# A change to a kernel

A Trainium2 kernel in raw Bass. Each change is traced through the code before it is run; then its result is given, and at the end why.

## The inputs

From the reference program:

~~~python
kernel_name = 'mk_adaln_attn_ffn_d1_seqx_r4_f1e08c'
~~~

The reference program's inputs, by name, type and shape:

~~~text
x: float32 [32, 64, 1024]
itok_B_0_15: int32 [32]
itok_B_0_7: int32 [32]
itok_B_2182_4065: int32 [32]
_lenS: int32 [32]
L0_cond_weights: float32 [16, 64, 64]
L0_attn_scales_q: float32 [8, 4096]
L0_attn_scales_k: float32 [8, 1024]
L0_attn_scales_v: float32 [8, 1024]
L0_attn_scales_o: float32 [32, 1024]
L0_attn_qw_q: int32 [1024, 4096]
L0_attn_qw_k: int32 [1024, 1024]
L0_attn_qw_v: int32 [1024, 1024]
L0_attn_qw_o: int32 [4096, 1024]
L0_cond2_W_sess: float32 [8, 64, 128]
L0_cond2_b_sess: float32 [8, 128]
L0_cond2_W2: float32 [128, 64]
L0_cond2_b2: float32 [64]
L0_ffn_W_base: float32 [1024, 1024]
L0_ffn_b_base: float32 [1024]
L0_ffn_W_router: float32 [8, 1024]
L0_ffn_A: float32 [8, 16, 1024]
L0_ffn_B: float32 [8, 1024, 16]
~~~

## The kernel

This version passes the check below. Parts that the changes do not touch are left out, as marked.

~~~python
import math
from contextlib import ExitStack
import concourse.bass as bass
from concourse import mybir
B, SEQ, H = 32, 64, 1024
TOK = B * SEQ
HD, NH, NKV = 128, 32, 8
REP = NH // NKV
HID, NEXP, RANK = 128, 8, 16
P = 128
KT = H // P
CH = 512
NC = TOK // CH
# ... lines 14 to 21 stand in the diff
ROPED = [u for u in UNITS if u != "v"]
WO_PIECES = 2 * REP
QKV_PIECES = 2 * NU
# ... lines 25 to 31 stand in the diff
P_UP = 2.0 ** 14
TINY = 2.0 ** -100
EXPONENT = 0x7F800000
# ... lines 35 to 37 left out
def build(nc, x, cond_rep, ids_rep, seq_rep, len_rep, cond_w, s_q, s_q_cols, s_k, s_v, s_o, q_q, q_k, q_v, q_o,
# ... lines 39 to 45 left out
    with ctx:
        def sb(name, shape, dt):
            return ctx.enter_context(nc.sbuf_tensor(name, shape, dt))
# ... lines 49 to 52 left out
        y = sb("y", [P, NT, H], f32)
        hid = sb("hid", [P, 2, KT, TOK], f16)
        QKV_END = 2 * KT * P * NU
        INT_END = QKV_END + KT * P * NI
        ACC_END = INT_END + 2 * CH * NI
        wts = sb("wts", [P, ACC_END + 2 * REP * H], f16)
        w_qkv = wts[:, 0:QKV_END].rearrange("p (u l k n) -> p u l k n", u=NU, l=2, k=KT)
        w_int = wts[:, QKV_END:INT_END].rearrange("p (u k n) -> p u k n", u=NI, k=KT)
        acc = wts[:, INT_END:ACC_END].bitcast(f32).rearrange("p (u n) -> p u n", u=NI)
        w_out = wts[:, ACC_END:].rearrange("p (h l n) -> p h l n", h=REP, l=2)
        int_stage = sb("int_stage", [P, CH], i32)
        int_raw = sb("int_raw", [P, NI * KT], f32)
        int_scale = sb("int_scale", [P, NI * KT], f32)
        work = sb("work", [P, 5632], f32)
# ... lines 67 to 71 left out
        qb = sb("qb", [P, 2, 2, CB, 2, SEQ], f16)
        kb = sb("kb", [P, 2, CH], f16)
        vb = sb("vb", [P, 2, CT, HD], f16)
        pp = sb("pp", [P, 2, CH], f16)
        pt = sb("pt", [P, 2, CT, P], f16)
        cb = sb("cb", [P, 2, REP, CH], f16)
        rmax = sb("rmax", [P, 2, CB], f32)
        rsum = sb("rsum", [P, 2, CB], f32)
        rinv = sb("rinv", [P, 2, CB], f32)
        cos_t = sb("cos_t", [P, SEQ], f32)
        sin_t = sb("sin_t", [P, SEQ], f32)
        mask_t = sb("mask_t", [P, SEQ], f32)
        id16 = sb("id16", [P, P], f16)
        small = sb("small", [P, 512], f32)
        misc = sb("misc", [P, 640], f32)
        stat = sb("stat", [P, 17 + WB_STATS], f32)
# ... lines 88 to 94 stand in the diff
        raw = hid[:, :, :, :].bitcast(f32).rearrange("p l k t -> p (l k t)")
        wc = cb[:, :, :, :].bitcast(f32).rearrange("p a h c -> p (a h c)").rearrange("p (i d) -> p i d", i=NT)
        tile_buf = [small[:, 0:CH], misc[:, 0:CH]]
        pj = [pb("pj0"), pb("pj1")]
        sa, sbk, ex = pb("sa"), pb("sbk"), pb("ex")
# ... lines 100 to 106 stand in the diff
                   stat_w stat_x stat_c2 stat_wb stat_x1 top_w top_x top_c2 top_wb top_x1
                   scal w_scales_ready h_scale_ready scales_ready
                   cond_done cond_hi cond_split
                   dq_scaled dq_hi w_ready int_in int_ready int_raw_in int_scaled kt_done kt_read added acc_read
                   proj_done proj_read rope_sum rope_hi qk_ready v_hi
                   scores_done masked rowmaxed shifted exps summed inverted probs probs_hi probs_split
                   tp_done pt_copied pv_done ctx_hi ctx_split o_done y_added wb_read
                   wsess_in masks_made wsess_masked onehot_made bias_done bias_ready c2_in small_split small_hi
                   h2_scale_ready wb_scale_ready x1_maxed hid_done gelu_done h2_hi h2_split src_done src_biased src_ready
# ... lines 116 to 118 left out
        S = {n: sem(n) for n in names.split()}
# ... lines 120 to 163 left out
        bias_t = small[:, 473:505]
# ... lines 165 to 174 left out
        def col(n, k=1):
            return sc[:, n:n + k]
        UNIT_SCALE = {u: col(S4 + {"k": 1, "v": 2}.get(u, 0)) for u in UNITS}
        def roped_index(j):
            return sum(1 for u in UNITS[:j] if u != "v")
        lg_bank = tp[:, :, :, :].bitcast(f32).rearrange("p l t n -> p (l t n)")
        base_bank = [cx[0], cx[1], sa, ex]
        gate_bank = [sbk, pj[0]]
        h_bank = [[cx[0], cx[1]], [pj[0], pj[1]]]
# ... lines 184 to 190 left out
        def w_out_piece(n, part):
            half, h = n // REP, n % REP
# ... lines 193 to 201 left out
        def tiles_at(t):
            return range(TILE_STARTS[t], TILE_STARTS[t + 1])
# ... lines 204 to 212 left out
        def load_cond(queue, i, odd, c):
            s = queue.value_load(cidx[0:1, ds(i * 2 + odd, 1)], min_val=0, max_val=15)
            queue.dma_start(wc[SEQ * odd:SEQ * (odd + 1), ds(i, 1), SEQ * odd:SEQ * (odd + 1)],
                            cond_w[ds(s, 1), :, :].rearrange("a c d -> c a d")).then_inc(wc_in[c], 16)
        @block.sync
        def _(sp):
# ... lines 219 to 224 left out
            sp.sem_inc(S["o_done"], YT)
            sp.sem_inc(S["y_added"], YT)
# ... lines 227 to 241 left out
            def load_piece(g, z):
                slot = z % 2
                if isinstance(g, int):
                    if PIECES * g + z >= 2:
                        sp.wait_ge(S["dq_scaled"], PIECES * g + z - 1)
                else:
                    sp.wait_ge(S["dq_scaled"], g * PIECES + (z - 1))
                if z < QKV_PIECES:
                    u, half = UNITS[z // 2], z % 2
                    qw, s = {"k": (q_k, s_k), "v": (q_v, s_v)}.get(u, (q_q, s_q))
                    col = g * HD if u in ("k", "v") else g * (REP * HD) + u * HD
# ... lines 253 to 258 left out
                else:
                    half, h = (z - QKV_PIECES) // REP, (z - QKV_PIECES) % REP
                    src = q_o[ds(g * (REP * HD) + h * HD, HD), half * 512:half * 512 + 512]
                    scale = s_o[ds(g * REP + h, 1), half * 512:half * 512 + 512].rearrange("a n -> (a n)").partition_broadcast(P)
                    sp.dma_start(stage[:, slot, 0, :].bitcast(i32), src).then_inc(staged[slot], 16)
                    sp.dma_start(stage[:, slot, 1, :], scale).then_inc(staged[slot], 16)
            def load_int(g, p):
                rows, at = 4 * P * (p % 2), g * (REP * HD) + (REP - NI + p // 2) * HD
                if not isinstance(g, int) or p:
                    sp.wait_ge(S["int_ready"], INT_PIECES * g + p)
                sp.dma_start(int_stage[:, :].rearrange("p (k n) -> p k n", k=4),
                             q_q[rows:rows + 4 * P, ds(at, HD)].rearrange("(k p) n -> p k n", p=P)).then_inc(S["int_in"], 16)
            def load_int_scales(g):
                at = g * HD
                if not isinstance(g, int):
# ... lines 274 to 277 left out
            for c in range(NC):
                with sp.Fori(CT * c, CT * (c + 1)) as i:
# ... lines 280 to 284 left out
                if c == 0:
# ... lines 286 to 288 left out
                    load_int(0, 0)
            for dst, src in ((cos_t, rope_cos), (sin_t, rope_sin), (mask_t, neg_mask), (id16, ident16)):
                sp.dma_start(dst[:, :], src).then_inc(S["consts_in"], 16)
            load_int(0, 1)
# ... lines 293 to 305 stand in the diff
                if k >= 2:
                    sp.wait_ge(S["wb_read"], k - 1)
                sp.dma_start(w32[:, k % 2, :], w_base_t[P * (k // 2):P * (k // 2 + 1), CH * (k % 2):CH * (k % 2 + 1)]).then_inc(wb_in[k % 2], 16)
            with sp.Fori(0, NT) as i:
                for odd in range(2):
                    s = sp.value_load(sidx[0:1, ds(i * 2 + odd, 1)], min_val=0, max_val=7)
                    sp.dma_start(ws[SEQ * odd:SEQ * (odd + 1), ds(i, 1), :],
                                 w_sess[ds(s, 1), :, :].rearrange("a c d -> c a d")).then_inc(S["wsess_in"], 16)
            sp.wait_ge(S["qk_ready"], len(ROPED) * NKV * NC)
            for dst, src in ((b2_t, b2.partition_broadcast(P)), (w2_t, w2), (bs_t, b_sess), (ids_t, ids_rep),
                             (len_t, len_rep), (seq_t, seq_rep), (row_t, row_of), (tt_t, t_of), (tri_t, tri),
                             (id32, ident32), (wr_t, w_router_t.rearrange("(k p) e -> p k e", p=P))):
                sp.dma_start(dst, src).then_inc(S["c2_in"], 16)
# ... lines 319 to 324 left out
            sp.wait_ge(S["probs_split"], 2 + 2 * NKV * NC)
            for z in range(WB_PIECES + A_PIECES):
                if z >= 2:
                    sp.wait_ge(S["wf_split"], z - 1)
                dst = wstage[:, z % 2, :]
                if z < A_PIECES:
                    dst = dst.rearrange("p (k n) -> p k n", k=4)
# ... lines 332 to 335 left out
                sp.dma_start(dst, src).then_inc(wf_in[z % 2], 16)
                if z == 1:
                    sp.wait_ge(S["o_done"], YT + YT * NKV * NC)
                    sp.dma_start(bc_t, b_cat).then_inc(S["bcat_in"], 16)
            sp.wait_ge(S["xf_split"], 2 * NT)
            for n in range(2):
                sp.dma_start(bb[n], b_base[512 * n:512 * (n + 1)].partition_broadcast(P)).then_inc(S["bb_in"], 16)
            for t in range(NT):
# ... lines 344 to 350 stand in the diff
            gp.memset(wc, 0.0).then_inc(S["wc_zero"], 1)
            def over_partitions(ready, count, lo, hi, done):
                gp.wait_ge(S[ready], count)
                gp.partition_all_reduce(top[:, lo:hi], stat[:, lo:hi], P, MAX).then_inc(S[done], 1)
# ... lines 355 to 370 stand in the diff
            over_partitions("stat_x1", 1, T_X1, T_X1 + 1, "top_x1")
            for i in range(NT):
                for kh in range(2):
                    gp.wait_ge(S["src_biased"], 2 * i + kh + 1)
                    tmp = src_tmp[i % 2][kh].rearrange("p (k e s) -> p k e s", e=2, s=SEQ)
                    gp.tensor_tensor(tmp, tmp, tm_t[:, 4 * kh:4 * kh + 4, 2 * i:2 * i + 2].unsqueeze(3).broadcast_to([P, 4, 2, SEQ]),
                                     ALU.mult).then_inc(S["src_ready"], 1)
        @block.vector
        def _(dve):
# ... lines 380 to 384 left out
            def dequant_scale(g, z):
                slot = z % 2
                dve.wait_ge(staged[slot], 32 * (PIECES // 2) * g + 32 * (z // 2 + 1))
                if not isinstance(g, int) or PIECES * g + z >= 2:
                    dve.wait_ge(S["w_ready"], PIECES * g + (z - 1))
                dve.scalar_tensor_tensor(out=w32[:, slot, :], in0=stage[:, slot, 0, :].bitcast(i32), scalar=-8.0,
                                         in1=stage[:, slot, 1, :], op0=ALU.add, op1=ALU.mult).then_inc(S["dq_scaled"], 1)
            def piece_dst(z, part):
                if z < QKV_PIECES:
                    return w_qkv[:, z // 2, part, 4 * (z % 2):4 * (z % 2) + 4, :].rearrange("p k n -> p (k n)")
                return w_out_piece(z - QKV_PIECES, part)
            def dequant_split(g, z):
                scale = UNIT_SCALE[UNITS[z // 2]] if z < QKV_PIECES else col(S4 + 3)
                dve.wait_ge(S["dq_hi"], PIECES * g + z + 1)
                dve.scalar_tensor_tensor(out=piece_dst(z, 1), in0=w32[:, z % 2, :], scalar=scale,
                                         in1=piece_dst(z, 0), op0=ALU.mult, op1=ALU.subtract).then_inc(S["w_ready"], 1)
            def dequant(g, z):
                dequant_scale(g, z)
                dequant_scale(g, z + 1)
                dequant_split(g, z)
                dequant_split(g, z + 1)
            def absmax(to, src, axis=X):
                return dve.tensor_reduce(to, src, axis, ALU.max, apply_absolute_value=True)
            def pow2(scale, inverse, of, n, b, bits_up):
                link(dve.tensor_scalar_max(of, of, TINY))
                link(dve.tensor_single_scalar(bits[:, b:b + n], of.bitcast(i32), EXPONENT, ALU.bitwise_and))
                link(dve.tensor_scalar(col(scale, n).bitcast(i32), bits[:, b:b + n], -1.0, float((254 + bits_up) << 23), ALU.mult, ALU.add))
# ... lines 412 to 418 left out
            def scale_ints(g):
                dve.wait_ge(S["int_raw_in"], 16 * g + 16)
                if not isinstance(g, int):
                    dve.wait_ge(S["kt_read"], NKT * NC * g)
# ... lines 423 to 439 left out
            for c in range(NC):
                for k in range(KT):
# ... lines 442 to 446 left out
                    dve.scalar_tensor_tensor(out=hid[:, 1, k, t], in0=cond_bank(n)[:, :], scalar=col(SH + c),
                                             in1=hid[:, 0, k, t], op0=ALU.mult, op1=ALU.subtract).then_inc(S["cond_split"], 1)
# ... lines 449 to 452 left out
                for z in FIRST_PIECES[c]:
                    dequant(0, z)
            def score_factors():
                link(dve.tensor_scalar(col(A, NC), col(ISH, NC), 1.0 / QKV_DOWN, None, ALU.mult))
                link(dve.tensor_scalar(col(QS, NC), col(A, NC), col(IS4), None, ALU.mult))
                link(dve.tensor_scalar(col(KS, NC), col(A, NC), col(IS4 + 1), HD ** -0.5, ALU.mult, ALU.mult))
                link(dve.tensor_tensor(col(F_SCORE, NC), col(QS, NC), col(KS, NC), ALU.mult))
                link(dve.tensor_scalar(col(AV, NC), col(A, NC), col(IS4 + 2), None, ALU.mult))
                link(dve.tensor_scalar(col(F_OUT, NC), col(AV, NC), col(IS4 + 3), None, ALU.mult))
# ... lines 462 to 487 left out
            def mask_sessions():
                dve.wait_ge(S["masks_made"], 1)
                dve.wait_ge(S["wsess_in"], 16 * B)
# ... lines 491 to 498 left out
            def rope(p4, j):
                g, c = p4
                m = 5 * NC * g + (5 * c + roped_index(j))
                if j < NU:
                    bank, ready, count = unit_bank[j], "proj_done", NU * NC * g + (NU * c + j + 1)
                    read, read_count = "proj_read", count
                else:
                    bank, ready, count = acc[:, j - NU, :], "added", NADD * NC * g + (NADD * c + (KT - 1) * (j - NU + 1))
                    read, read_count = "acc_read", NI * NC * g + (NI * c + j - NU + 1)
                a = ra[:, roped_index(j) % 2, :].rearrange("p (b s) -> p b s", b=CB)
                b = rb[:, :].rearrange("p (b s) -> p b s", b=CB)
                src = bank[:, :].rearrange("p (b s) -> p b s", b=CB)
                dve.wait_ge(S[ready], count)
                if not isinstance(g, int) or m >= 2:
                    dve.wait_ge(S["qk_ready"], m - (1 if roped_index(j) else 0))
                dve.tensor_tensor(a, src, tables(cos_t, CB), ALU.mult)
                half = HD // 2
                if not isinstance(g, int) or m >= 1:
                    dve.wait_ge(S["rope_sum"], m)
                dve.tensor_tensor(b[0:half], src[half:HD], sin_t[half:HD, :].unsqueeze(1).broadcast_to([half, CB, SEQ]), ALU.mult)
                dve.tensor_tensor(b[half:HD], src[0:half], sin_t[0:half, :].unsqueeze(1).broadcast_to([half, CB, SEQ]),
                                  ALU.mult).then_inc(S[read], 1)
                dve.wait_ge(S[read], read_count)
                dve.tensor_tensor(a, a, b, ALU.add).then_inc(S["rope_sum"], 1)
            def rope_split(p4, j):
                g, c = p4
                m = 5 * NC * g + (5 * c + roped_index(j))
                a = ra[:, roped_index(j) % 2, :].rearrange("p (b s) -> p b s", b=CB)
                dve.wait_ge(S["rope_hi"], m + 1)
                dve.tensor_tensor(rope_write(j, 1), a, rope_write(j, 0), ALU.subtract).then_inc(S["qk_ready"], 1)
            def v_split(p4):
                g, c = p4
                dve.wait_ge(S["v_hi"], NC * g + (c + 1))
                dve.scalar_tensor_tensor(out=vb[:, 1, :, :].rearrange("p t d -> p (t d)"), in0=unit_bank[V_AT][:, :], scalar=QKV_DOWN,
                                         in1=vb[:, 0, :, :].rearrange("p t d -> p (t d)"), op0=ALU.mult,
                                         op1=ALU.subtract).then_inc(S["proj_read"], 1)
            def soft_mask(g, c, h):
                r = 2 * NC * g + (2 * c + h)
                dve.wait_ge(S["scores_done"], r + 1 + 2)
                dve.wait_ge(S["probs_split"], r + 1)
                dve.scalar_tensor_tensor(out=sm[:, h, :, :], in0=score_bank[h][:, :].rearrange("p (b s) -> p b s", b=CB),
                                         scalar=col(F_SCORE + c), in1=tables(mask_t, CB), op0=ALU.mult,
                                         op1=ALU.add).then_inc(S["masked"], 1)
            def soft_shift(g, c, h):
                r = 2 * NC * g + (2 * c + h)
                dve.wait_ge(S["masked"], r + 1)
                dve.reduce_max(rmax[:, h, :], sm[:, h, :, :], X).then_inc(S["rowmaxed"], 1)
                dve.wait_ge(S["rowmaxed"], r + 1)
                dve.tensor_tensor(sm[:, h, :, :], sm[:, h, :, :], rmax[:, h, :].unsqueeze(2).broadcast_to([P, CB, SEQ]),
                                  ALU.subtract).then_inc(S["shifted"], 1)
            def soft_norm(g, c, h):
                r = 2 * NC * g + (2 * c + h)
                dve.wait_ge(S["exps"], r + 1)
                dve.reduce_sum(rsum[:, h, :], sm[:, h, :, :], X).then_inc(S["summed"], 1)
                dve.wait_ge(S["summed"], r + 1)
                dve.reciprocal(rinv[:, h, :], rsum[:, h, :]).then_inc(S["inverted"], 1)
                dve.wait_ge(S["inverted"], r + 1)
                dve.scalar_tensor_tensor(out=sm[:, h, :, :], in0=sm[:, h, :, :], scalar=P_UP,
                                         in1=rinv[:, h, :].unsqueeze(2).broadcast_to([P, CB, SEQ]), op0=ALU.mult,
                                         op1=ALU.mult).then_inc(S["probs"], 1)
# ... lines 559 to 569 left out
            def ctx_lo(g, c, h):
                r = 2 * NC * g + (2 * c + h)
                for e in range(2):
                    dve.wait_ge(S["ctx_hi"], 4 * NC * g + (4 * c + 2 * h + e + 1))
                    last = dve.scalar_tensor_tensor(out=ctx_dst(h, e, 1), in0=ctx_src(e), scalar=1.0 / P_UP,
                                                    in1=ctx_dst(h, e, 0), op0=ALU.mult, op1=ALU.subtract)
                last.then_inc(S["ctx_split"], 1)
            def x1_max(c, t):
                dve.wait_ge(S["y_added"], YT * NC * (NKV - 1) + (YT * c + t + 1 + YT))
                i, half = out_tile(t)
                return absmax(x1max[:, YT * c + t:YT * c + t + 1], y[:, CT * c + i, 512 * half:512 * half + 512])
            def add_out(g, c, ahead, between, last=False):
                banks = early_bank if last and c == NC - 2 else out_bank
                for t in range(YT):
                    dve.wait_ge(S["o_done"], YT * NC * g + (YT * c + t + 1 + YT))
                    i, half = out_tile(t)
                    dst = y[:, CT * c + i, 512 * half:512 * half + 512]
                    dve.scalar_tensor_tensor(out=dst, in0=banks[t % len(banks)][:, :], scalar=col(F_OUT + c), in1=dst,
                                             op0=ALU.mult, op1=ALU.add).then_inc(S["y_added"], 1)
                    if last and t:
                        x1_max(c, t - 1)
# ... lines 591 to 610 stand in the diff
                if ahead:
                    extra(0)
                pt_copy(g, c, 0)
                soft_norm(g, c, 1)
                if ahead:
                    rope_split(ahead, 0)
                prob_split(g, c, 1)
                if ahead:
                    rope(ahead, 1)
                pt_copy(g, c, 1)
# ... lines 621 to 637 stand in the diff
                    pass
                def wo_between(t):
                    if t < 2:
                        dequant(g, PIECES - REP + 2 * t)
                def nxt_between(t):
                    if t in NEXT_AT:
                        dequant(g + 1, 2 * NEXT_AT.index(t))
# ... lines 645 to 647 left out
                def wo_next(t):
                    if t in (3, 4):
                        dequant(g + 1, QKV_PIECES + 2 * (t - 3))
                def wb_stats(t):
                    for k in (2 * t, 2 * t + 1):
# ... lines 653 to 660 stand in the diff
                    elif t == 4:
                        small_scales()
                    elif t == 5:
                        small_operands()
                    elif t == 6:
                        mask_sessions()
                for c in range(NC):
                    ahead = (g, c + 1) if c + 1 < NC else (None if last else (g + 1, 0))
                    extra = scales if not last and c == 3 else nothing
                    if last:
                        between = (wo_between, wb_stats, soft_between, small_between)[c]
                    else:
                        between = (wo_between, nothing, nxt_between, wo_next)[c]
                    end = step(g, c, ahead, extra, between, last)
# ... lines 675 to 680 stand in the diff
                    rope_split((0, 0), j)
                if j < 3:
                    dequant(0, 4 + 2 * j)
# ... lines 684 to 696 stand in the diff
                                          op0=ALU.mult, op1=ALU.mult))
# ... lines 698 to 705 stand in the diff
                        dve.wait_ge(S["h2_hi"], 4 * i + 2 * e + th + 1)
                        t = slice(512 * th, 512 * th + 512)
                        dve.scalar_tensor_tensor(out=h2[i % 2][:, 1, e, t], in0=g32[:, e, t], scalar=col(SH2),
# ... lines 709 to 713 left out
            def source_bias(i):
                if i >= 2:
                    dve.wait_ge(S["xf_split"], 2 * (i - 1))
                for kh in range(2):
                    dve.wait_ge(S["src_done"], 2 * i + kh + 1)
                    dve.scalar_tensor_tensor(out=src_tmp[i % 2][kh].rearrange("p (m s) -> p m s", s=SEQ),
                                             in0=score_bank[kh][:, :].rearrange("p (m s) -> p m s", s=SEQ),
                                             scalar=col(F_SRC), in1=b2_t.unsqueeze(1).broadcast_to([P, 8, SEQ]),
                                             op0=ALU.mult, op1=ALU.add).then_inc(S["src_biased"], 1)
# ... lines 723 to 728 left out
            link(dve.tensor_tensor(mx, mx, stat[:, T_B2:T_B2 + 1], ALU.add))
# ... lines 730 to 765 left out
            step_of(dve.tensor_tensor(g4, g4, q4, ALU.add))
# ... lines 767 to 779 left out
            for n in range(2 * NT):
                dst = y[:, n // 2, 512 * (n % 2):512 * (n % 2) + 512]
                dve.wait_ge(S["base_done"], n + 1)
                dve.scalar_tensor_tensor(out=dst, in0=base_bank[n % 4][:, :], scalar=col(F_BASE), in1=dst,
                                         op0=ALU.mult, op1=ALU.add).then_inc(S["base_added"], 1)
                dve.wait_ge(S["base_added"], n + 1)
                dve.tensor_tensor(dst, dst, bb[n % 2], ALU.add).then_inc(S["result"], 1)
        @block.scalar
        def _(act):
            def piece_dst(z):
                if z < QKV_PIECES:
                    return w_qkv[:, z // 2, 0, 4 * (z % 2):4 * (z % 2) + 4, :].rearrange("p k n -> p (k n)")
                return w_out_piece(z - QKV_PIECES, 0)
            def dequant_hi(g, z):
                scale = UNIT_SCALE[UNITS[z // 2]] if z < QKV_PIECES else col(S4 + 3)
                act.wait_ge(S["dq_scaled"], PIECES * g + z + 1)
                act.activation(piece_dst(z), w32[:, z % 2, :], ACT.Copy, scale=scale).then_inc(S["dq_hi"], 1)
            act.wait_ge(S["idx_in"], 32)
            act.wait_ge(S["wc_zero"], 1)
            for c in range(ACT_CHUNKS):
                with act.Fori(CT * c, CT * (c + 1)) as i:
                    load_cond(act, i, 1, c)
            def int_piece(g, p):
                act.wait_ge(S["int_in"], 16 * INT_PIECES * g + 16 * (p + 1))
                act.activation(w_int[:, p // 2, 4 * (p % 2):4 * (p % 2) + 4, :].rearrange("p k n -> p (k n)"), int_stage[:, :],
                               ACT.Copy, bias=-8.0).then_inc(S["int_ready"], 1)
            for c in range(NC):
# ... lines 807 to 813 left out
                for z in FIRST_PIECES[c]:
                    dequant_hi(0, z)
                    dequant_hi(0, z + 1)
                if c in (0, NC - 1):
                    int_piece(0, int(c > 0))
            def rope_hi(p4, j):
                g, c = p4
                m = 5 * NC * g + (5 * c + roped_index(j))
                a = ra[:, roped_index(j) % 2, :].rearrange("p (b s) -> p b s", b=CB)
                u = UNITS[j]
                dst = kb[:, 0, :].rearrange("p (b s) -> p b s", b=CB) if u == "k" else qb[:, u // 2, 0, :, u % 2, :]
                act.wait_ge(S["rope_sum"], m + 1)
                act.wait_ge(S["scores_done"], 2 * NC * g + 2 * c + 2)
                act.activation(dst, a, ACT.Copy).then_inc(S["rope_hi"], 1)
            def v_hi(p4):
                g, c = p4
                act.wait_ge(S["proj_done"], NU * NC * g + (NU * c + V_AT + 1))
                act.wait_ge(S["pv_done"], 2 * NC * g + 2 * c + 2)
                act.activation(vb[:, 0, :, :].rearrange("p t d -> p (t d)"), unit_bank[V_AT][:, :], ACT.Copy,
                               scale=QKV_DOWN).then_inc(S["v_hi"], 1)
            def exps(g, c, h):
                act.wait_ge(S["shifted"], 2 * NC * g + (2 * c + h + 1))
                act.activation(sm[:, h, :, :], sm[:, h, :, :], ACT.Exp).then_inc(S["exps"], 1)
# ... lines 837 to 841 left out
            def ctx_hi(g, c, h):
                r = 2 * NC * g + (2 * c + h)
                act.wait_ge(S["pv_done"], r + 1 + 2)
                act.wait_ge(S["o_done"], YT * NC * g + YT * c + YT)
                for e in range(2):
                    act.activation(ctx_dst(h, e, 0), ctx_src(e), ACT.Copy, scale=1.0 / P_UP).then_inc(S["ctx_hi"], 1)
            def read_tile(p4, n):
                g, c = p4
                i, k = n // KT, n % KT
                first = isinstance(g, int) and g == c == 0
                a = (KT - 1) * i + k - 1
                if n == 0:
                    act.wait_ge(S["int_scaled"], g + 1)
                act.wait_ge(S["kt_done"], NKT * NC * g + (NKT * c + n + 1))
# ... lines 856 to 864 stand in the diff
            def step(g, c, ahead, extra, tail, last=False):
                if ahead or not last:
                    exps(g, c, 0)
                prob_hi(g, c, 0)
                exps(g, c, 1)
                if ahead:
                    rope_hi(ahead, 0)
                    extra(0)
                prob_hi(g, c, 1)
                if ahead:
                    rope_hi(ahead, 1)
# ... lines 876 to 900 stand in the diff
                    pass
                def pair(g, z):
                    dequant_hi(g, z)
                    dequant_hi(g, z + 1)
                def wo_tail(t):
                    if t == 0:
                        act.wait_ge(S["o_done"], YT * NC * g + YT)
                    if t < 2:
                        pair(g, PIECES - REP + 2 * t)
                def next_int(p):
                    act.wait_ge(S["kt_done"], NKT * NC * g + (NKT * (NC - 1) + KT * (p // 2 + 1)))
                    int_piece(g + 1, p)
                def nxt_tail(t):
                    if t in NEXT_AT:
                        j = NEXT_AT.index(t)
                        act.wait_ge(S["proj_done"], NU * NC * g + (NU * (NC - 1) + j + 1))
                        pair(g + 1, 2 * j)
                    if t == YT - 1:
                        next_int(0)
# ... lines 920 to 925 stand in the diff
                def small_tail(t):
                    if t == YT - 1:
                        act.wait_ge(S["scales_ready"], 1)
                        for dst, src, scale in small_parts():
                            act.activation(dst(0), src, ACT.Copy, scale=scale).then_inc(S["small_hi"], 1)
                for c in range(NC):
                    ahead = (g, c + 1) if c + 1 < NC else (None if last else (g + 1, 0))
                    if last:
                        step(g, c, ahead, nothing, (wo_tail, nothing, nothing, small_tail)[c], last)
# ... lines 935 to 960 stand in the diff
            def source_hi(i):
                for kh in range(2):
# ... lines 963 to 965 left out
            def copy_lora(c):
                act.wait_ge(S["lora_done"], CT * (c + 1))
                act.activation(hw[:, CH * c:CH * (c + 1)], ex[:, :], ACT.Copy).then_inc(S["lora_copied"], 1)
            for i in range(NT):
                tiles = [(e, th) for e in range(2) for th in range(2)]
                for n, (e, th) in enumerate(tiles):
                    act.wait_ge(S["hid_done"], 4 * i + n + 1)
                    if i:
                        act.wait_ge(S["h2_split"], 4 * (i - 1) + n + 1)
                    act.activation(g32[:, e, 512 * th:512 * th + 512], h_bank[e][th][:, :], ACT.Gelu,
# ... lines 976 to 981 stand in the diff
                                   ACT.Copy, scale=col(SH2)).then_inc(S["h2_hi"], 1)
                wf_hi(i)
# ... lines 984 to 996 left out
        def _(pe):
            mm = nc.tensor.matmul
            for c in range(NC):
                pe.wait_ge(x_in[c], 16)
                pe.wait_ge(wc_in[c], 16 * CB)
                for k in range(KT):
                    n = c * KT + k
                    if n >= len(cond_banks):
                        pe.wait_ge(S["cond_split"], n - len(cond_banks) + 1)
# ... lines 1006 to 1009 left out
            PARTS = ((0, 0), (0, 1), (1, 0))
            def project(p4, j):
# ... lines 1012 to 1020 stand in the diff
                        pe.wait_ge(S["kt_read"], NKT * NC * g + (NKT * c - j))
                bank = unit_bank[j]
                if UNITS[j] == "v":
                    for i in range(CT):
                        for k in range(KT):
                            for lw, lh in PARTS:
                                last = mm(bank[:, P * i:P * (i + 1)], hid[:, lw, k, CH * c + P * i:CH * c + P * (i + 1)],
                                          w_qkv[:, j, lh, k, :], start=(k == 0 and (lw, lh) == (0, 0)),
                                          stop=(k == KT - 1 and (lw, lh) == (1, 0)))
                else:
                    for k in range(KT):
                        for lw, lh in PARTS:
                            last = mm(bank[:, :], w_qkv[:, j, lw, k, :], hid[:, lh, k, CH * c:CH * (c + 1)],
                                      start=(k == 0 and (lw, lh) == (0, 0)), stop=(k == KT - 1 and (lw, lh) == (1, 0)))
                last.then_inc(S["proj_done"], 1)
            def project_tile(p4, n):
                g, c = p4
                i, k = n // KT, n % KT
                first = isinstance(g, int) and g == c == 0
                if k % 4 == 0:
                    pe.wait_ge(S["int_ready"], INT_PIECES * g + (2 * i + k // 4 + 1))
# ... lines 1042 to 1048 stand in the diff
                   stop=True).then_inc(S["kt_done"], 1)
            def scores(g, c, h, early=False):
                pe.wait_ge(S["qk_ready"], 5 * NC * g + (5 * c + (3, 5)[h]))
                pe.wait_ge(S["y_added"], YT * NC * g + YT * c + (0 if early else (YT - 1, YT)[h]))
                for b in range(CB):
                    for lq, lk in PARTS:
                        last = mm(score_bank[h][:, SEQ * b:SEQ * (b + 1)], qb[:, h, lq, b, :, :].rearrange("p h s -> p (h s)"),
                                  kb[:, lk, SEQ * b:SEQ * (b + 1)], start=(lq, lk) == (0, 0), stop=(lq, lk) == (1, 0))
                last.then_inc(S["scores_done"], 1)
# ... lines 1058 to 1065 left out
            def weigh_values(g, c, h):
                r = 2 * NC * g + (2 * c + h)
                pe.wait_ge(S["proj_read"], NU * NC * g + (NU * c + V_AT + 1))
# ... lines 1069 to 1078 left out
            def project_out(g, c, ahead, early=False):
                banks = early_bank if early else out_bank
                for t in range(YT):
# ... lines 1082 to 1087 stand in the diff
                            pe.wait_ge(S["masked"], 2 * NC * g + (2 * c + 2))
                    if t % CT == 0:
                        pe.wait_ge(S["w_ready"], PIECES * g + (QKV_PIECES + REP * (1 + t // CT)))
                    if t == 2 and ahead:
                        pe.wait_ge(S["proj_read"], NU * NC * g + NU * (c + 2))
                    if t == 0 or t >= len(banks):
                        pe.wait_ge(S["y_added"], YT * NC * g + (YT * c + YT + (t - len(banks) + 1 if t else -1)))
                    i, half = out_tile(t)
                    n0 = 512 * half
                    for h in range(REP):
                        if ahead and h == REP // 2:
                            for n in tiles_at(t)[2:]:
                                project_tile(ahead, n)
                        if t == 0 and h == REP // 2:
                            pe.wait_ge(S["ctx_split"], 2 * NC * g + (2 * c + 2 + 2))
                        for lc, lw in PARTS:
                            last = mm(banks[t % len(banks)][:, :], cb[:, lc, h, P * i:P * (i + 1)], w_out[:, h, lw, n0:n0 + 512],
                                      start=(h == 0 and (lc, lw) == (0, 0)), stop=(h == REP - 1 and (lc, lw) == (1, 0)))
                    last.then_inc(S["o_done"], 1)
            def step(g, c, ahead, early=False, scored=False):
                if not scored:
                    scores(g, c, 0)
                if ahead:
                    project(ahead, 0)
                scores(g, c, 1)
                if ahead:
                    project(ahead, 1)
                transpose_probs(g, c, 0)
                if ahead:
                    project(ahead, 2)
# ... lines 1118 to 1139 stand in the diff
                group(g)
            group(NKV - 1, last=True)
            pe.wait_ge(S["onehot_made"], 1)
            pe.wait_ge(S["y_added"], YT * NC * NKV + YT - 2)
            mm(ex[:, 0:B], bs_t, hot_t, start=True, stop=True).then_inc(S["bias_done"], 1)
            pe.wait_ge(S["wsess_masked"], 1)
            def hidden2(i):
                for e in range(2):
                    rows = slice(SEQ * e, SEQ * (e + 1))
                    if i == 0 and e == 1:
                        pe.wait_ge(S["y_added"], YT * NC * NKV + YT)
# ... lines 1151 to 1168 left out
            def route_and_lora(i):
# ... lines 1170 to 1181 left out
                for k in range(KT):
                    for la, lx in PARTS:
                        last = mm(ex[:, tokens], a16[:, la, k, :], xpart(c, lx)[:, k, tokens],
# ... lines 1185 to 1197 left out
            def base(n):
                c, i, n0 = n // YT, (n // 2) % CT, 512 * (n % 2)
# ... lines 1200 to 1222 left out
            for n in range(2 * NT):
                if n >= 4:
                    base(n)
                pe.wait_ge(S["lora_ready"], n // YT + 1)
# ... lines 1227 to 1272 left out
~~~

## The check

Each version is built for the chip and then run in the instruction-level simulator with its race detector on. The run must end, and the outputs must be finite and agree with the reference within bounds. A version can fail by a data race, a semaphore race, a deadlock, NaN or inf, wrong values, a read of memory that it has not written, or a refusal by the build. The simulator fills memory that was never written with NaN and refuses most reads of bytes that still belong to an earlier tile.

## Change 1, to the kernel above

~~~diff
--- before.py
+++ after.py
@@ -14,8 +14,8 @@
 CB = CH // SEQ
 CT = CH // P
 NT = TOK // P
-UNITS = ("k", 0, 1, "v", 2, 3)
-NU, NI = 4, 2
+UNITS = ("k", 0, "v", 1, 2, 3)
+NU, NI = 3, 3
 V_AT = UNITS.index("v")
 NKT = NI * KT
 NADD = NI * (KT - 1)
@@ -25,7 +25,7 @@
 PIECES = WO_PIECES + QKV_PIECES
 INT_PIECES = 2 * NI
 YT = 2 * CT
-TILE_STARTS = (2, 4, 7, 10, 12, 14, 16, 16, 16)
+TILE_STARTS = (4, 6, 9, 12, 15, 18, 21, 24, 24)
 W_BITS = 11
 H_BITS = 14
 QKV_DOWN = 2.0 ** -26
@@ -88,7 +88,7 @@
         top = sb("top", [P, 17], f32)
         wbmax = stat[:, 17:17 + WB_STATS]
         x1max = sb("x1max", [P, NC * YT], f32)
-        sc = sb("sc", [P, 80], f32)
+        sc = sb("sc", [P, 68], f32)
         bits = sb("bits", [P, 16], i32)
         cidx = sb("cidx", [1, B], i32)
         sidx = sb("sidx", [1, B], i32)
@@ -100,7 +100,7 @@
         tp = pb("tp", (P, 2, CT, P), f16)
         cx = [pb("cx0"), pb("cx1")]
         score_bank = [sbk, sa]
-        unit_bank = [pj[0], pj[1], pj[0], ex]
+        unit_bank = [pj[0], pj[1], ex]
         out_bank = [sbk, sa, ex]
         early_bank = [cx[0], cx[1], ex]
         names = """consts_in idx_in stats_in stats2_in wc_zero
@@ -293,13 +293,17 @@
             for z in range(2, PIECES):
                 load_piece(0, z)
                 if z in (5, 7):
-                    load_int(0, (z - 1) // 2)
+                    load_int(0, z - 3)
+                    load_int(0, z - 2)
             with sp.Fori(1, NKV) as g:
                 for z in range(PIECES):
                     if z == QKV_PIECES:
                         load_int_scales(g)
-                        for p in range(INT_PIECES):
+                        for p in range(INT_PIECES - 2):
                             load_int(g, p)
+                    if z == QKV_PIECES + 2:
+                        load_int(g, INT_PIECES - 2)
+                        load_int(g, INT_PIECES - 1)
                     load_piece(g, z)
             sp.wait_ge(S["w_ready"], PIECES * NKV)
             for k in range(WB_STATS):
@@ -344,7 +348,7 @@
                 sp.wait_ge(S["result"], 2 * (t + 1))
                 sp.dma_start(out[P * t:P * (t + 1), :], y[:, t, :]).then_inc(S["stored"], 16)
             sp.wait_ge(S["stored"], 16 * NT)
-        NEXT_AT = (0, 1, 2, 4)
+        NEXT_AT = (0, 1, 4)
         FIRST_PIECES = ((0,), (), (), (2,))
         @block.gpsimd
         def _(gp):
@@ -355,16 +359,16 @@
             over_partitions("stat_w", 1, T_CW, T_S4 + 4, "top_w")
             for c in range(NC):
                 over_partitions("stat_x", c + 1, T_X + c, T_X + c + 1, "top_x")
-            with gp.Fori(0, NC * NKV) as s:
-                for n in range(NKT):
+            with gp.Fori(0, NC * NKV // 2) as s:
+                for odd, n in ((odd, n) for odd in range(2) for n in range(NKT)):
                     i, k = n // KT, n % KT
                     if k == 0:
                         continue
                     a = (KT - 1) * i + k - 1
-                    gp.wait_ge(S["kt_read"], NKT * s + (n + 1))
+                    gp.wait_ge(S["kt_read"], 2 * NKT * s + (NKT * odd + n + 1))
                     if k > 1:
-                        gp.wait_ge(S["added"], NADD * s + a)
-                    gp.tensor_tensor(acc[:, i, :], acc[:, i, :], tile_buf[a % 2], ALU.add).then_inc(S["added"], 1)
+                        gp.wait_ge(S["added"], 2 * NADD * s + (NADD * odd + a))
+                    gp.tensor_tensor(acc[:, i, :], acc[:, i, :], tile_buf[(NADD * odd + a) % 2], ALU.add).then_inc(S["added"], 1)
             over_partitions("stat_wb", 1, T_WB, T_WB + 1, "top_wb")
             over_partitions("stat_c2", 1, T_A, T_W2 + 1, "top_c2")
             over_partitions("stat_c2", 1, T_WS, T_BS + 1, "top_c2")
@@ -591,20 +595,21 @@
                     if ahead and t in ROPE_AFTER:
                         rope(ahead, NU + ROPE_AFTER.index(t))
                     if ahead and t - 1 in ROPE_AFTER:
-                        rope_split(ahead, NU + int(t == YT - 1))
+                        rope_split(ahead, NU + ROPE_AFTER.index(t - 1))
                     between(t)
+                if ahead:
+                    rope_split(ahead, NU + NI - 1)
                 if last:
                     return x1_max(c, YT - 1)
             dve.wait_ge(S["consts_in"], 64)
-            ROPE_AFTER = (3, 6)
+            ROPE_AFTER = (2, 5, 7)
             def step(g, c, ahead, extra, between, last=False):
                 if ahead or not last:
                     soft_mask(g, c, 0)
                     soft_shift(g, c, 0)
                 if ahead:
                     rope(ahead, 0)
-                if ahead or not last:
-                    soft_norm(g, c, 0)
+                soft_norm(g, c, 0)
                 soft_mask(g, c, 1)
                 prob_split(g, c, 0)
                 soft_shift(g, c, 1)
@@ -621,17 +626,10 @@
                 if ahead:
                     rope_split(ahead, 1)
                     extra(1)
-                    rope(ahead, 2)
                 ctx_lo(g, c, 0)
-                if ahead:
-                    rope_split(ahead, 2)
-                    extra(2)
                 ctx_lo(g, c, 1)
                 if ahead:
                     v_split(ahead)
-                if last and c == NC - 2:
-                    soft_mask(g, c + 1, 0)
-                    soft_shift(g, c + 1, 0)
                 return add_out(g, c, ahead, between, last)
             def group(g, last=False):
                 def nothing(j):
@@ -653,8 +651,9 @@
                         dve.wait_ge(wb_in[k % 2], 16 * (k // 2 + 1))
                         absmax(wbmax[:, k:k + 1], w32[:, k % 2, :]).then_inc(S["wb_read"], 1)
                 def soft_between(t):
-                    if t == 1:
-                        soft_norm(g, NC - 1, 0)
+                    if t == 6:
+                        soft_mask(g, NC - 1, 0)
+                        soft_shift(g, NC - 1, 0)
                 def small_between(t):
                     if t == 1:
                         small_stats()
@@ -675,6 +674,7 @@
                 return end
             for j in range(NU):
                 if j == V_AT:
+                    score_factors()
                     v_split((0, 0))
                 else:
                     rope((0, 0), j)
@@ -684,13 +684,13 @@
             for j in range(NU, NU + NI):
                 rope((0, 0), j)
                 rope_split((0, 0), j)
-            dequant(0, PIECES - REP - 2)
-            score_factors()
             with dve.Fori(0, NKV - 1) as g:
                 group(g)
             group(NKV - 1, last=True).then_inc(S["x1_maxed"], 1)
             dve.wait_ge(S["x1_maxed"], 1)
             dve.reduce_max(stat[:, T_X1:T_X1 + 1], x1max[:, :], X).then_inc(S["stat_x1"], 1)
+            dve.wait_ge(S["bias_done"], 1)
+            dve.tensor_copy(bias_t, ex[:, 0:B]).then_inc(S["bias_ready"], 1)
             dve.wait_ge(S["top_x1"], 1)
             m, mx = col(BOUND), col(BOUND_X)
             link(dve.scalar_tensor_tensor(out=m, in0=top[:, T_X1:T_X1 + 1], scalar=float(SEQ), in1=top[:, T_WS:T_WS + 1],
@@ -698,8 +698,6 @@
             link(dve.tensor_tensor(m, m, top[:, T_BS:T_BS + 1], ALU.add))
             pow2(SH2, ISH2, m, 1, 0, H_BITS).then_inc(S["h2_scale_ready"], 1)
             dve.wait_ge(S["h2_scale_ready"], 1)
-            dve.wait_ge(S["bias_done"], 1)
-            dve.tensor_copy(bias_t, ex[:, 0:B]).then_inc(S["bias_ready"], 1)
             def h2_lo(i):
                 for e in range(2):
                     for th in range(2):
@@ -856,9 +854,9 @@
                 if k == 0:
                     dst = acc[:, i, :]
                     if not first:
-                        act.wait_ge(S["acc_read"], NI * NC * g + (NI * c + i - 1))
+                        act.wait_ge(S["acc_read"], NI * NC * g + (NI * c + i + 1 - NI))
                 else:
-                    dst = tile_buf[a % 2]
+                    dst = tile_buf[(NADD * c + a) % 2]
                     if not first or a >= 2:
                         act.wait_ge(S["added"], NADD * NC * g + (NADD * c + a - 1))
                 act.activation(dst, tile_bank(n, first)[:, :], ACT.Copy, scale=int_scale[:, n:n + 1]).then_inc(S["kt_read"], 1)
@@ -876,25 +874,26 @@
                     extra(1)
                 ctx_hi(g, c, 0)
                 if ahead:
-                    rope_hi(ahead, 2)
                     extra(2)
-                    read_tile(ahead, 0)
-                    read_tile(ahead, 1)
+                    for n in range(TILE_STARTS[0]):
+                        read_tile(ahead, n)
                 ctx_hi(g, c, 1)
                 if ahead:
                     v_hi(ahead)
-                if last and c == NC - 2:
-                    exps(g, c + 1, 0)
                 for t in range(YT):
                     if ahead:
                         for n in tiles_at(t):
                             read_tile(ahead, n)
-                        if t == 4:
+                        if t == 3:
                             rope_hi(ahead, NU)
-                        if t == 7:
+                        if t == 6:
                             rope_hi(ahead, NU + 1)
                     if t:
                         tail(t - 1)
+                if last and c == NC - 2:
+                    exps(g, c + 1, 0)
+                if ahead:
+                    rope_hi(ahead, NU + 2)
                 tail(YT - 1)
             def group(g, last=False):
                 def nothing(j=0):
@@ -920,6 +919,8 @@
                 def ints(j):
                     next_int(j + 1)
                 def wo_next(t):
+                    if t in (0, 2):
+                        next_int(INT_PIECES - 2 + t // 2)
                     if t in (3, 4):
                         act.wait_ge(S["o_done"], YT * NC * g + (YT * (NC - 1) + YT + CT))
                         pair(g + 1, QKV_PIECES + 2 * (t - 3))
@@ -935,26 +936,26 @@
                     else:
                         step(g, c, ahead, ints if c == 3 else nothing, (wo_tail, nothing, nxt_tail, wo_next)[c])
             for j in range(NU):
+                for n in (KT * j, KT * j + 1):
+                    read_tile((0, 0), n)
                 if j == V_AT:
                     v_hi((0, 0))
                 else:
                     rope_hi((0, 0), j)
-                for n in range(4 * j, 4 * j + 4):
+                for n in range(KT * j + 2, KT * (j + 1)):
                     read_tile((0, 0), n)
                 if j < 3:
                     dequant_hi(0, 4 + 2 * j)
                     dequant_hi(0, 5 + 2 * j)
                 if j < 2:
-                    int_piece(0, 2 + j)
+                    int_piece(0, 2 + 2 * j)
+                    int_piece(0, 3 + 2 * j)
             for j in range(NU, NU + NI):
                 rope_hi((0, 0), j)
-            for z in (PIECES - REP - 2, PIECES - REP - 1):
-                dequant_hi(0, z)
             with act.Fori(0, NKV - 1) as g:
                 group(g)
             group(NKV - 1, last=True)
             act.wait_ge(S["bias_ready"], 1)
-            act.wait_ge(S["h2_scale_ready"], 1)
             def wf_hi(z):
                 act.wait_ge(wf_in[z % 2], 16 * (z // 2 + 1))
                 act.activation(wf_dst(z, 0), wstage[:, z % 2, :], ACT.Copy, scale=wf_scale(z)).then_inc(S["wf_hi"], 1)
@@ -976,6 +977,8 @@
                                    bias=bias_t[:, 2 * i + e:2 * i + e + 1]).then_inc(S["gelu_done"], 1)
                 if i >= 2:
                     act.wait_ge(S["src_done"], 2 * (i - 1))
+                if i == 0:
+                    act.wait_ge(S["h2_scale_ready"], 1)
                 for n, (e, th) in enumerate(tiles):
                     act.wait_ge(S["gelu_done"], 4 * i + n + 1)
                     act.activation(h2[i % 2][:, 0, e, 512 * th:512 * th + 512], g32[:, e, 512 * th:512 * th + 512],
@@ -1012,9 +1015,7 @@
                 g, c = p4
                 n = NU * NC * g + (NU * c + j)
                 pe.wait_ge(S["w_ready"], PIECES * g + 2 * (j + 1))
-                if j == 2:
-                    pe.wait_ge(S["proj_read"], NU * NC * g + (NU * c + 1))
-                elif not (isinstance(g, int) and g == c == 0):
+                if not (isinstance(g, int) and g == c == 0):
                     if j == V_AT:
                         pe.wait_ge(S["y_added"], YT * NC * g + YT * c)
                     else:
@@ -1042,7 +1043,7 @@
                 if n >= 2:
                     pe.wait_ge(S["kt_read"], NKT * NC * g + (NKT * c + n - 1))
                 elif not first:
-                    pe.wait_ge(S["proj_read"], NU * NC * g + (NU * c + 2 + n))
+                    pe.wait_ge(S["proj_read"], NU * NC * g + (NU * c + 2 - n))
                 bank = tile_bank(n, first)
                 mm(bank[:, :], w_int[:, i, k, :], hid[:, 0, k, CH * c:CH * (c + 1)], start=True, stop=False)
                 mm(bank[:, :], w_int[:, i, k, :], hid[:, 1, k, CH * c:CH * (c + 1)], start=False,
@@ -1082,6 +1083,8 @@
                     if ahead:
                         for n in tiles_at(t)[:2]:
                             project_tile(ahead, n)
+                    if t == 5 and early:
+                        scores(*ahead, 0, early=True)
                     if t == 0:
                         pe.wait_ge(S["ctx_split"], 2 * NC * g + (2 * c + 1 + 2 + int(early)))
                         if not early:
@@ -1118,22 +1121,21 @@
                 weigh_values(g, c, 0)
                 transpose_probs(g, c, 1)
                 if ahead:
-                    project(ahead, 3)
-                    project_tile(ahead, 0)
-                    project_tile(ahead, 1)
+                    for n in range(TILE_STARTS[0]):
+                        project_tile(ahead, n)
                 weigh_values(g, c, 1)
-                if early:
-                    scores(*ahead, 0, early=True)
                 project_out(g, c, ahead, early)
             def group(g, last=False):
                 for c in range(NC):
                     step(g, c, (g, c + 1) if c + 1 < NC else (None if last else (g + 1, 0)),
                          early=last and c == NC - 2, scored=last and c == NC - 1)
             pe.wait_ge(S["consts_in"], 64)
-            pe.wait_ge(S["cond_split"], NC * KT)
+            pe.wait_ge(S["cond_split"], NC * KT - 3)
             for j in range(NU):
                 project((0, 0), j)
-                for n in range(4 * j, 4 * j + 4):
+                if j == 0:
+                    pe.wait_ge(S["cond_split"], NC * KT)
+                for n in range(KT * j, KT * (j + 1)):
                     project_tile((0, 0), n)
             pe.wait_ge(S["proj_read"], NU)
             with pe.Fori(0, NKV - 1) as g:
~~~

### Trace

1. The diff in order.
- Constants: `UNITS`, `NU, NI = 3, 3`, `TILE_STARTS`. Derived values are V_AT=2, QKV_PIECES=6, PIECES=14, INT_PIECES=6, NKT=24, NADD=21.
- `sc` goes from 80 to 68 columns; `unit_bank` becomes pj0, pj1, ex.
- SP: integer loads are regrouped (`int_in`, `int_ready`).
- `NEXT_AT` loses an entry.
- GpSimd: two chunks per trip, with a new `tile_buf` parity.
- DVE: ropes at t=2,5,7 and a trailing split; `soft_norm` unconditional; `extra(2)` and the third pj unit gone; early softmax at t=6; `score_factors` and the bias copy moved.
- ACT: `acc_read`, `tile_buf`, tile and rope order, `exps` late, `next_int` 4 and 5, `h2_scale_ready` moved.
- PE: `cond_split` minus 3, v projected third, tile wait `2 - n`, early scores at t=5.

2. Space. `wts` was 8192+2048+2048+8192 = 20480 elements. It is now 6144+3072+3072+8192 = 20480, so unchanged. `int_raw` and `int_scale` grow from 64 to 96 bytes each (+64), and `sc` shrinks by 48, a net +16. The printed tensors: hid and y 131072, wts 40960, work 22528, qb and cb 16384, kb, vb, pp and pt 8192, int_stage 2048, integer scales 192, small and misc 4608, tables and id16 1024, r* 192. These give 227200. With stat (WB_STATS near 16), top, x1max, sc, bits and the indices the sum is near 228120, against 229376 active bytes. The passing code already exceeded 208 KiB, so the full 16 KiB scratch carveout cannot be in force. About 1.2 KB of the active bytes is left before any scratch carveout, and 16 bytes likely fit. Whether a `sc` column reaches 68 is in omitted lines.

3. Weight pieces. The start dequantises 0-3 by `FIRST_PIECES`, then `4 + 2 * j` for j=0,1,2 gives 4-9. `wo_between` adds 10-13. PE waits for `QKV_PIECES + REP * (1 + t // CT)` = 10 at t=0 and 14 at t=4. Next group: `NEXT_AT` gives 0-5 and `wo_next` gives 6-9. The removed `dequant(0, PIECES - REP - 2)` would have been piece 8 again, so its removal is right. ACT issues the same pairs in the same order.

4. Integer loads at start. Can SP block on `load_int(0, 3)`, which needs int_ready 3? Pieces 4 and 5 were issued before it; ACT j=0 reads tiles 0-7 (pieces 0,1), splits 4 and 5, then runs int_piece 2 and 3. That releases it. At z=7, `load_int(0,5)` needs int_ready 5, from int_piece 4 after dequant_hi 6,7; piece 7 was issued first. Tile 8 needs int_ready 3 and tile 16 needs 5; both are met by the preceding j.

5. Integer loads in a group. `next_int(0)` comes at the end of c=2; 1,2,3 through `extra` in c=3; 4 at tail(0) and 5 at tail(2). Tiles at t: 4-5, 6-8, 9-11, 12-14, 15-17, 18-20, 21-23, none. Tile 16 (t=4) follows piece 4, and tile 20 (t=5) follows piece 5. SP reaches `load_int(g,4)` after pieces 6 and 7, whose waits are dq_scaled 14g+5 and +6, satisfied at c=2, t=4. `load_int(g,5)` waits for int_ready 6g+5, set by tail(0). Piece 8 then waits for piece 6 being scaled at DVE t=3. No cycle. Overwrites wait for kt_done 8, 16 and 24 of chunk 3, the last readers.

6. Adds. NADD=21 is odd. ACT uses `(NADD * c + a) % 2`; GpSimd uses `(NADD * odd + a) % 2` with odd = c%2, and 84 per group is even. Chunk 1, a=0 is buffer 1 on both sides. ACT waits for added 21c+a-1, which covers the add two earlier. The last trip s=15, odd=1 expects kt_read 768 = 24·32. `acc_read` for chunk 1, i=0 is 3+0+1-3 = 1, the earlier unit 0. It agrees.

7. PSUM tile banks. `tile_bank` is omitted. The old waits 2+n imply n=0 on pj1 and n=1 on pj0; the new `2 - n` asks for units k,0 read before pj1, and k before pj0. `project` j=0 waits for kt_read 24c, j=1 for 24c-1; tile 22 is on pj1, tile 23 on pj0. Correct. The v unit in ex waits for `y_added` YT*c, all outputs of the preceding step, and project_out t=2 waits for `proj_read` NU*(c+2) before taking ex back.

8. Does the shortened `cond_split` wait let PE overwrite a cond bank? Count 29 leaves n=29,30,31 unread while `project((0,0),0)` writes pj0. `cond_banks` is omitted; pj0 is safe if it is not among these three. Chunk 0 of hid is complete at 8. The full wait precedes the tiles, pj1 and ex. This stays unproved.

9. Rope ordering. Unit NU: tile 7 is read at ACT t=1, rope at DVE t=2, rope_hi at ACT t=3, split at DVE t=3. NU+1: tile 15 at t=4, rope 5, rope_hi 6, split 6. NU+2: tile 23 at t=6, rope 7, rope_hi after the loop, split after the loop. `ra` slots go 0,1,0,1,0, and the next chunk's index 0 waits for qk_ready m. From t=3 on, PE waits for y_added only through t-3, so DVE waiting on ACT's tile reads makes no cycle through that wait.

10. Early scores, last group. At t=5 PE waits for qk_ready 5c+3: k, 0 and unit 1, the last split at DVE t=3. The bank sbk is free, since `early_bank` is cx0, cx1, ex, the y_added wait covers step c=1, and the `ctx_split` wait at t=0 covers DVE's `soft_mask` read of it in step c=2. DVE masks and shifts at t=6 and ACT's `exps` follows its loop before rope_hi(NU+2). DVE's final split then waits for that rope_hi. `soft_norm(g,3,0)` now runs in step 3 exactly once, since the old t=1 call is gone.

11. PE runs tiles 0-3 before `weigh_values(1)`: tile 2 needs tile 0 read, and ACT reads it after ctx_hi(0), whose pv_done comes from the earlier `weigh_values(0)`. No deadlock. DVE's dropped `extra(2)` matters only if `scales` acts on j=2; its body is omitted.

12. Tail. `bias_t` lies in small, whose tile_buf use ended before c=3. The bias matmul waits for y_added through t=5, ex's last output. ACT first reads `col(SH2)` in the h2 activation, and `if i == 0: act.wait_ge(S["h2_scale_ready"], 1)` precedes it. The Gelu uses only bias_t, after bias_ready.

13. No printed line fails. The riskiest new access is PE's write of pj0 under `cond_split` 29, whose bank list is unseen; next are `sc` at 68 and the `scales` body. The riskiest one that closes is the reuse of tile_buf, closed by the added wait at 21c+a-1. The forecast is a pass.

Verdict before the run: it passes the check (chance of passing: 77 in 100).

### Result

The version passed the check.

## Why change 1 passed

A near version failed with a data race:

~~~text
RaceCondition: Single-core race (core 0)
READ(qb) without proper synchronization with prior op WRITE(qb) which is DVE instruction #175, but this READ is only synchronized with DVE instructions through #174.
Prior Instruction I-1545 : DVE TensorTensor wait:S[rope_hi]>=R[DVE_tmp_1518] out=[dt.float16@qb_set+1088:[[4096, 128], [128, 8], [1, 64]]] in=[dt.float32@work_set+3072:[[5632, 128], [1, 512]], dt.float16@qb_set+64:[[4096, 128], [128, 8], [1, 64]]] op=AluOpType.subtract  update:S[qk_ready]++1
[cut]
~~~

From that version to this one:

~~~diff
--- before.py
+++ after.py
@@ -596,5 +596,5 @@
                         rope(ahead, NU + ROPE_AFTER.index(t))
                     if ahead and t - 1 in ROPE_AFTER:
-                        rope_split(ahead, NU + int(t == YT - 1))
+                        rope_split(ahead, NU + ROPE_AFTER.index(t - 1))
                     between(t)
                 if ahead:
~~~

The easiest place to break was the choice of unit to split. With `ROPE_AFTER = (2, 5, 7)` the in-loop splits fall at t=3 and t=6, and `NU + ROPE_AFTER.index(t - 1)` gives NU and NU+1. The line after the loop splits NU+2. ACT's `rope_hi` order matches. The five increments of `qk_ready` per chunk are thus k, 0, 1, 2, 3, as `(3, 5)[h]` in `scores` assumes.

The near version kept `NU + int(t == YT - 1)`. That fitted the old splits at t=4 and t=7, but at t=6 it gives NU again. Unit 1's low half is written a second time and unit 2's never in that step. The message shows it: `qb_set+1088`, subtracting `qb_set+64`, is half 0, low part, second head, so unit 1. `scores` for h=0 waits for the third `qk_ready` and, outside the early call, for the `y_added` of t=6, which DVE issues just before the split at t=6. So the fourth `qk_ready`, the repeated write, is unordered with its read. The message cuts off the reader; it is likely that matmul.

The rule comes from code and message: a count wait covers only the writes up to that count. The values the near version would compute were not run.

On a chip. No chip run of this version is shown, and a pass in the simulator leaves that open.

The trace in hindsight. The forecast was right. Step 9 decided it: it places the splits of NU, NU+1 and NU+2 at t=3, t=6 and after the loop, and step 10 ties `scores` to the third `qk_ready`. Step 9 states the unit at t=6 without evaluating `NU + ROPE_AFTER.index(t - 1)`, the very line that matters.

Steps 2, 7, 8 and 11 rested on left-out lines. The pass settles for the simulator that `sc` at 68 columns builds, that `cond_split` 29 leaves no race on pj0, and that dropping `extra(2)` on DVE is harmless to the outputs.

To carry over. When a change adds a third trip point to a list such as `ROPE_AFTER`, evaluate every index expression that was written for two points at each new t, and match the sequence of units against the counts the readers wait for.
